# A change to a kernel

A Trainium2 kernel in Tile. Each change is traced through the code before it is run; then its result is given, and at the end why.

## The inputs

The reference program's inputs, by name, type and shape:

~~~text
x: float32 [4, 1024, 1024]
fside_BxSxS_0: float32 [4, 1024, 1024]
cond_512: float32 [4, 256]
L0_cond_w: float32 [1024]
L0_cond_u: float32 [1024]
L0_ffn_weight: float32 [1024, 1024]
L0_ffn_bias: float32 [1024]
~~~

## The kernel

This version passes the check below.

~~~python
from contextlib import ExitStack
import math
import concourse.bass as bass
import concourse.tile as tile
from concourse import mybir
from concourse.masks import make_identity
from concourse._compat import with_exitstack
F32 = mybir.dt.float32
F32R = mybir.dt.float32r
AF = mybir.ActivationFunctionType
ALU = mybir.AluOpType
AX = mybir.AxisListType
E30 = math.exp(30.0)
G_MIN = 2.0**-40
F32_MAX = 3.4028234663852886e38
@with_exitstack
def kernel_body(
    ctx: ExitStack,
    tc: tile.TileContext,
    x: bass.AP,
    kv: bass.AP,
    time_emb: bass.AP,
    w: bass.AP,
    u: bass.AP,
    weight: bass.AP,
    bias: bass.AP,
    out: bass.AP,
):
    nc = tc.nc
    P = 128
    B, T, C = x.shape
    TD = time_emb.shape[1]
    NT = T // P
    NC = C // P
    H = 512
    NH = T // H
    PER = H // P
    const = ctx.enter_context(tc.tile_pool(name="const", bufs=1))
    gpool = ctx.enter_context(tc.tile_pool(name="gpool", bufs=3 * NC))
    rows = ctx.enter_context(tc.tile_pool(name="rows", bufs=2))
    gate_rows = ctx.enter_context(tc.tile_pool(name="gate_rows", bufs=3))
    resid = ctx.enter_context(tc.tile_pool(name="resid", bufs=2))
    work = ctx.enter_context(tc.tile_pool(name="work", bufs=2))
    eu_pool = ctx.enter_context(tc.tile_pool(name="eu_pool", bufs=3))
    own = ctx.enter_context(tc.tile_pool(name="own", bufs=2))
    den_pool = ctx.enter_context(tc.tile_pool(name="den_pool", bufs=3))
    num_pool = ctx.enter_context(tc.tile_pool(name="num_pool", bufs=3))
    ps_c = ctx.enter_context(tc.tile_pool(name="ps_c", bufs=1, space=bass.MemoryType.PSUM))
    ps_k = ctx.enter_context(tc.tile_pool(name="ps_k", bufs=1, space=bass.MemoryType.PSUM))
    ps_g = ctx.enter_context(tc.tile_pool(name="ps_g", bufs=1, space=bass.MemoryType.PSUM))
    ps_o = ctx.enter_context(tc.tile_pool(name="ps_o", bufs=2, space=bass.MemoryType.PSUM))
    ps_t = ctx.enter_context(tc.tile_pool(name="ps_t", bufs=1, space=bass.MemoryType.PSUM))
    k_rows = {}
    sg_rows = {}
    x_res = {}
    x_pairs = {}
    k_ps = {}
    sg_ps = {}
    dens = {}
    nums = {}
    eus = {}
    euks = {}
    gated = {}
    inits = {}
    prods = {}
    z_sb = {}
    turned = {}
    w_rows = {}
    def log_exp_tables():
        nc.scalar.preload_act_table_set("natural_log_exp_and_others")
    def column_block(t, g):
        b, cc = divmod(g, NC)
        return t[b, :, cc * P : (cc + 1) * P].rearrange("(n p) c -> p n c", p=P)
    def load_k(g):
        t = rows.tile([P, NT, P], F32, tag="k_rows", name=f"k_rows_{g}")
        nc.sync.dma_start(out=t, in_=column_block(kv, g))
        k_rows[g] = t
    def load_gate(g):
        t = gate_rows.tile([P, NT, P], F32, tag="sg_rows", name=f"sg_rows_{g}")
        nc.sync.dma_start(out=t, in_=column_block(x, g))
        sg_rows[g] = t
    def act_gate(g):
        nc.scalar.activation(sg_rows[g], sg_rows[g], AF.Sigmoid)
    def group(q):
        b, r = divmod(q, NH * NC)
        h, oc = divmod(r, NC)
        return b, h, oc
    def pair_of(t, q):
        b, h, oc = group(q)
        return t[b, h * H : (h + 1) * H, oc * P : (oc + 2) * P].rearrange(
            "(n p) c -> p n c", p=P
        )
    def hold(q, t):
        x_pairs[q] = t
        x_res[q], x_res[q + 1] = t[:, :, :P], t[:, :, P:]
    def stage(q):
        t = resid.tile([P, PER, 2 * P], F32, tag="x_res", name=f"staged_{q}")
        hold(q, t)
    def store(q):
        nc.sync.dma_start(out=pair_of(out, q), in_=x_pairs[q])
    def add_x(b, n):
        rows = slice(2 * n * P, 2 * (n + 1) * P)
        nc.gpsimd.dma_start(
            out=out[b, rows, :], in_=x[b, rows, :], accum_op=ALU.add, max_dma_last_dim=8192
        )
    def column(tag, *shape):
        return const.tile([P, *shape], F32, tag=tag, name=tag)
    ident = column("ident", P)
    make_identity(nc, ident)
    setup = own.tile([P, T], F32, tag="euk", name="setup")
    ub_rows = setup[: 2 * NC, :P]
    w_channels = setup[:NC, H : H + P]
    ones = setup[:B, P : 2 * P]
    emb = setup[:B, 2 * P : 2 * P + TD]
    tf_col = const.tile([B, 1], F32, tag="tf_col", name="tf_col")
    tf_diag = const.tile([B, B], F32, tag="tf_diag", name="tf_diag")
    wub = column("wub", 3, NC)
    bias_col = wub[:, 2, :]
    half = column("half", B)
    neg_s = column("neg_s", B)
    ew = column("ew", NC)
    dec0 = column("dec0", NC)
    decay = column("decay", B, NC)
    gain = column("gain", B, NC)
    inv_g = column("inv_g", B, NC)
    ln_g = column("ln_g", B, NC)
    u_g = column("u_g", B, NC)
    top = column("top", B, NC)
    floor = column("floor", B, NC)
    bank = ps_c.tile([P, H], F32, tag="bank", name="bank")
    decay_ps = bank[:, : B * NC].rearrange("p (b n) -> p b n", n=NC)
    edge = column("edge", B, NC)
    def scalars_of_batches():
        nc.vector.memset(ones, 1.0)
        nc.vector.tensor_reduce(tf_col, emb, AX.X, ALU.add)
        nc.scalar.activation(tf_col, tf_col, AF.Exp, scale=-1.0)
        nc.vector.tensor_scalar(tf_col, tf_col, 1.0, F32_MAX, ALU.add, ALU.min)
        nc.vector.reciprocal(tf_col, tf_col)
        nc.vector.tensor_scalar(tf_diag, ident[:B, :B], tf_col, None, ALU.mult)
    def spread_tf():
        tf = ps_t.tile([P, B], F32, tag="turned", name="tf")
        nc.tensor.matmul(tf, ones, tf_diag, start=True, stop=True)
        return tf
    def decay_of_channels(wub_ps):
        nc.tensor.transpose(wub_ps[:, :NC], w_channels, ident[:NC, :NC])
        nc.vector.tensor_copy(wub[:, 0, :], wub_ps[:, :NC])
        nc.scalar.activation(ew, wub[:, 0, :], AF.Exp)
        nc.scalar.activation(dec0, ew, AF.Exp, scale=-1.0)
    def others_of_channels(wub_ps):
        ub = wub_ps[:, NC : 3 * NC]
        nc.tensor.transpose(ub, ub_rows, ident[: 2 * NC, : 2 * NC])
        nc.scalar.copy(wub[:, 1:, :], ub.rearrange("p (i n) -> p i n", n=NC))
    def over_batches(t):
        return t.unsqueeze(1).to_broadcast([P, B, NC])
    def scalars_of_both(tf):
        nc.vector.tensor_scalar(half, tf, 0.5, 0.5, ALU.mult, ALU.add)
        nc.vector.tensor_mul(
            decay, over_batches(dec0), half.unsqueeze(2).to_broadcast([P, B, NC])
        )
        nc.vector.tensor_copy(decay_ps, decay)
        nc.gpsimd.tensor_scalar(gain, decay, -1.0, 1.0, ALU.mult, ALU.add)
        nc.gpsimd.tensor_scalar(edge, decay, 1.0, None, ALU.add)
        nc.gpsimd.tensor_mul(gain, gain, edge)
        nc.gpsimd.tensor_scalar(gain, gain, G_MIN, None, ALU.max)
    def scalars_of_own_terms():
        nc.scalar.activation(ln_g, gain, AF.Ln)
        nc.gpsimd.tensor_sub(u_g, over_batches(wub[:, 1, :]), ln_g)
        nc.vector.reciprocal(inv_g, gain)
        nc.gpsimd.tensor_scalar(top, inv_g, E30, None, ALU.mult)
        nc.gpsimd.tensor_mul(edge, decay, inv_g)
        nc.gpsimd.tensor_scalar(floor, inv_g, 1e-8, None, ALU.mult)
    def scalars_needed_late(tf):
        nc.vector.tensor_scalar(neg_s, tf, -0.2, -0.8, ALU.mult, ALU.add)
        nc.gpsimd.tensor_scalar(neg_s, neg_s, 1.0 / C, None, ALU.mult)
    wT = const.tile([P, NC, C], F32R, tag="wT", name="wT")
    alpha = const.tile([P, NC], F32, tag="alpha", name="alpha")
    out_scale = column("out_scale", B, NC)
    shift = const.tile([P, 1], F32, tag="shift", name="shift")
    def load_weight(oc):
        wr = resid.tile([P, C], F32, tag="x_res", name=f"w_rows_{oc}")
        nc.sync.dma_start(out=wr, in_=weight[oc * P : (oc + 1) * P, :])
        w_rows[oc] = wr
    def prepare_weight(oc):
        wr = w_rows[oc]
        for h in range(NC // PER):
            tr = ps_o.tile([P, PER, P], F32, tag="po", name=f"wtr_{oc}_{h}")
            for j in range(PER):
                ic = h * PER + j
                nc.tensor.transpose(tr[:, j, :], wr[:, ic * P : (ic + 1) * P], ident)
            nc.scalar.activation(
                wT[:, h * PER : (h + 1) * PER, oc * P : (oc + 1) * P],
                tr,
                AF.Sign,
                scale=2.0**100,
                bias=shift,
            )
        nc.scalar.activation(wr, wr, AF.Abs, accum_out=alpha[:, oc : oc + 1])
    def out_scales():
        for b in range(B):
            nc.scalar.activation(
                out_scale[:, b, :], alpha, AF.Copy, scale=neg_s[:, b : b + 1]
            )
    def pe_transpose_k(g):
        kT = ps_k.tile([P, T], F32, tag="kT", name=f"kT_{g}")
        for s in range(NT):
            nc.tensor.transpose(kT[:, s * P : (s + 1) * P], k_rows[g][:, s, :], ident)
        k_ps[g] = kT
    def pe_transpose_gate(g):
        t = ps_g.tile([P, T], F32, tag="sgT", name=f"sgT_{g}")
        for s in range(NT):
            nc.tensor.transpose(t[:, s * P : (s + 1) * P], sg_rows[g][:, s, :], ident)
        sg_ps[g] = t
    def act_exponentials(g):
        b, cc = divmod(g, NC)
        den = den_pool.tile([P, T], F32, tag="den", name=f"den_{g}")
        nc.scalar.activation(den, k_ps[g], AF.Exp)
        dens[g] = den
    def act_own_exponentials(g):
        b, cc = divmod(g, NC)
        eu = eu_pool.tile([P, T], F32, tag="eu", name=f"eu_{g}")
        nc.scalar.activation(eu, k_ps[g], AF.Exp, bias=u_g[:, b, cc : cc + 1])
        eus[g] = eu
    halves = [slice(h * H, (h + 1) * H) for h in range(NH)]
    first_parts = [slice(0, H // 2), slice(H // 2, H), slice(H, T)]
    first_rows = []
    first_ps = []
    def load_first_k():
        for i, ts in enumerate(first_parts):
            t = rows.tile([P, NT, P], F32, tag="k_rows", name="k_rows_0") if i == 0 else (
                eu_pool.tile([P, NT, P], F32, tag="eu", name=f"k_rows_0_{i}")
            )
            blocks = slice(ts.start // P, ts.stop // P)
            nc.sync.dma_start(out=t[:, blocks, :], in_=column_block(kv, 0)[:, blocks, :])
            first_rows.append(t)
            if i == 0:
                nc.sync.dma_start(out=emb, in_=time_emb)
    def pe_transpose_first_k(i):
        ts = first_parts[i]
        pool, tag = (ps_k, "kT") if i == 2 else (ps_o, "po")
        t = pool.tile([P, ts.stop - ts.start], F32, tag=tag, name=f"kT_0_{i}")
        for j in range(ts.start // P, ts.stop // P):
            at = j * P - ts.start
            nc.tensor.transpose(t[:, at : at + P], first_rows[i][:, j, :], ident)
        first_ps.append(t)
    def act_first_exponentials(i):
        if i == 0:
            dens[0] = den_pool.tile([P, T], F32, tag="den", name="den_0")
        nc.scalar.activation(dens[0][:, first_parts[i]], first_ps[i], AF.Exp)
    def first_numerator(i):
        ts = first_parts[i]
        if i == 0:
            nums[0] = num_pool.tile([P, T], F32, tag="num", name="num_0")
        num = nums[0]
        nc.vector.scalar_tensor_tensor(
            num[:, ts], dens[0][:, ts], E30, first_ps[i], ALU.min, ALU.mult
        )
        nc.vector.tensor_tensor_scan(
            num[:, ts],
            decay_ps[:, 0, :1].to_broadcast([P, ts.stop - ts.start]),
            num[:, ts],
            num[:, ts.start - 1 : ts.start] if i else 0.0,
            ALU.mult,
            ALU.add,
        )
    def first_own_terms():
        eu = eu_pool.tile([P, T], F32, tag="eu", name="eu_0")
        euk = own.tile([P, T], F32, tag="euk", name="euk_0")
        eus[0], euks[0] = eu, euk
        for i, ts in enumerate(first_parts):
            nc.scalar.activation(eu[:, ts], first_ps[i], AF.Exp, bias=u_g[:, 0, :1])
            nc.vector.scalar_tensor_tensor(
                euk[:, ts], eu[:, ts], top[:, 0, :1], first_ps[i], ALU.min, ALU.mult
            )
    def pool_clamp(g):
        nc.gpsimd.tensor_scalar(dens[g], dens[g], E30, 0.0, ALU.min, ALU.max)
    def dve_numerator_terms(g):
        num = num_pool.tile([P, T], F32, tag="num", name=f"num_{g}")
        nc.vector.scalar_tensor_tensor(num, dens[g], E30, k_ps[g], ALU.min, ALU.mult)
        nums[g] = num
    def dve_own_terms(g):
        b, cc = divmod(g, NC)
        euk = own.tile([P, T], F32, tag="euk", name=f"euk_{g}")
        nc.vector.scalar_tensor_tensor(
            euk, eus[g], top[:, b, cc : cc + 1], k_ps[g], ALU.min, ALU.mult
        )
        euks[g] = euk
    def decay_row(g):
        b, cc = divmod(g, NC)
        return decay_ps[:, b, cc : cc + 1].to_broadcast([P, T])
    def forward(g, t):
        nc.vector.tensor_tensor_scan(t, decay_row(g), t, 0.0, ALU.mult, ALU.add)
    def act_edge(g, t, which):
        b, cc = divmod(g, NC)
        init = work.tile([P, 1], F32, tag=which, name=f"{which}_{g}")
        nc.scalar.activation(
            init, t[:, T - 1 :], AF.Copy, scale=edge[:, b, cc : cc + 1]
        )
        inits[g, which] = init
    def backward(g, t, which):
        back = t[:, ::-1]
        nc.vector.tensor_tensor_scan(
            back, decay_row(g), back, inits[g, which], ALU.mult, ALU.add
        )
    def dma_own_numerator(g):
        nc.gpsimd.dma_start(out=nums[g], in_=euks[g], accum_op=ALU.add)
    def dve_denominator(g, ts=slice(0, T)):
        b, cc = divmod(g, NC)
        nc.vector.scalar_tensor_tensor(
            dens[g][:, ts], eus[g][:, ts], top[:, b, cc : cc + 1], dens[g][:, ts],
            ALU.min, ALU.add,
        )
    def floor_den(g, ts=slice(0, T), engine=nc.gpsimd):
        b, cc = divmod(g, NC)
        engine.tensor_scalar(
            dens[g][:, ts], dens[g][:, ts], F32_MAX, floor[:, b, cc : cc + 1],
            ALU.min, ALU.max,
        )
    def act_log(g, ts=slice(0, T)):
        b, cc = divmod(g, NC)
        nc.scalar.activation(
            eus[g][:, ts], dens[g][:, ts], AF.Ln, scale=gain[:, b, cc : cc + 1]
        )
    def act_reciprocal(g, ts=slice(0, T)):
        b, cc = divmod(g, NC)
        rec = eus[g][:, ts]
        nc.scalar.activation(
            rec, rec, AF.Exp, scale=-1.0, bias=ln_g[:, b, cc : cc + 1]
        )
    def den_product(g, ts=slice(0, T), engine=nc.gpsimd):
        engine.tensor_mul(dens[g][:, ts], dens[g][:, ts], eus[g][:, ts])
    def num_product(g, ts=slice(0, T), engine=nc.gpsimd):
        engine.tensor_mul(nums[g][:, ts], nums[g][:, ts], eus[g][:, ts])
    def dve_newton_gate(g, ts=slice(0, T)):
        den = dens[g][:, ts]
        nc.vector.scalar_tensor_tensor(
            den, den, -2.0, sg_ps[g][:, ts], ALU.add, ALU.mult
        )
    def gated_product(g, ts=slice(0, T), engine=nc.gpsimd):
        engine.tensor_mul(nums[g][:, ts], dens[g][:, ts], nums[g][:, ts])
    def act_hi(g, h):
        t = gpool.tile([P, 2, H], F32R, tag="gated", name=f"gated_{g}_{h}")
        nc.scalar.copy(t[:, 0, :], nums[g][:, h * H : (h + 1) * H])
        gated[divmod(g, NC) + (h,)] = t
    def lo_part(g, h, engine=nc.gpsimd):
        t = gated[divmod(g, NC) + (h,)]
        engine.tensor_sub(
            t[:, 1, :], nums[g][:, h * H : (h + 1) * H], t[:, 0, :].bitcast(F32)
        )
    def pe_product(q, blocks):
        b, h, oc = group(q)
        if q not in prods:
            prods[q] = ps_o.tile([P, H], F32, tag="po", name=f"po_{q}")
        for cc in blocks:
            for i in range(2):
                nc.tensor.matmul(
                    prods[q],
                    wT[:, cc, oc * P : (oc + 1) * P],
                    gated[b, cc, h][:, i, :],
                    start=(cc == 0 and i == 0),
                    stop=(cc == NC - 1 and i == 1),
                )
    def act_scale(q):
        b, h, oc = group(q)
        one = slice(oc, oc + 1)
        z = work.tile([P, H], F32, tag="z", name=f"z_{q}")
        nc.scalar.activation(
            z, prods[q], AF.Identity, scale=out_scale[:, b, one], bias=bias_col[:, one]
        )
        z_sb[q] = z
    def pe_turn(q):
        t = ps_t.tile([P, PER, P], F32, tag="turned", name=f"turned_{q}")
        for s in range(PER):
            nc.tensor.transpose(t[:, s, :], z_sb[q][:, s * P : (s + 1) * P], ident)
        turned[q] = t
    wide = {}
    x_rows = {}
    last = B - 1
    def load_x_rows(n, pool, tag):
        t = pool.tile([P, C], F32, tag=tag, name=f"x_rows_{n}")
        nc.sync.dma_start(out=t, in_=x[last, n * P : (n + 1) * P, :])
        x_rows[n] = t
    alpha_of_rows = const.tile([NC, P], F32, tag="alpha_of_rows", name="alpha_of_rows")
    alpha_dram = nc.dram_tensor("alpha_of_last", (C,), F32, kind="Internal").ap()
    def store_alpha():
        t = ps_t.tile([NC, P], F32, tag="turned", name="alpha_turned")
        nc.tensor.transpose(t, out_scale[:, last, :], ident)
        nc.scalar.copy(alpha_of_rows, t)
        nc.sync.dma_start(
            out=alpha_dram.rearrange("(n p) -> n p", p=P), in_=alpha_of_rows
        )
    def load_along_rows(pool, tag, name, values):
        t = pool.tile([P, C], F32, tag=tag, name=name)
        nc.sync.dma_start(out=t, in_=values.unsqueeze(0).to_broadcast([P, C]))
        return t
    def open_wide(n, part):
        if n == 2:
            wide[2, 0] = ps_t.tile([P, H], F32, tag="turned", name="wide_t")
            wide[2, 1] = bank
        elif n in (0, 3, 5):
            pool, tag = (ps_g, "sgT") if n == 3 else (ps_k, "kT")
            t = pool.tile([P, 2, H], F32, tag=tag, name=f"wide_{n}")
            wide[n, 0], wide[n, 1] = t[:, 0, :], t[:, 1, :]
        else:
            t = ps_o.tile([P, H], F32, tag="po", name=f"wide_{n}_{part}")
            wide[n, part] = t
    def pe_wide_columns(t, n, cols, blocks):
        h, s = divmod(n, PER)
        for cc in blocks:
            for i in range(2):
                nc.tensor.matmul(
                    t,
                    gated[last, cc, h][:, i, s * P : (s + 1) * P],
                    wT[:, cc, cols],
                    start=(cc == 0 and i == 0),
                    stop=(cc == NC - 1 and i == 1),
                )
    def pe_wide_product(n, part, blocks):
        if (n, part) not in wide:
            open_wide(n, part)
        pe_wide_columns(wide[n, part], n, columns(part), blocks)
    def dve_add_bias(n):
        nc.vector.tensor_add(x_rows[n], x_rows[n], bias_rows)
    def columns(part):
        return slice(part * H, (part + 1) * H)
    def leave_columns(ps, n, cols):
        width = cols.stop - cols.start
        t = work.tile([P, width], F32, tag="z", name=f"wide_{n}_{cols.start}")
        nc.vector.tensor_mul(t, ps, alpha_rows[:, cols])
        xs = x_rows[n][:, cols]
        nc.vector.tensor_add(xs, xs, t)
    def leave_wide(n, part):
        leave_columns(wide[n, part], n, columns(part))
    def store_wide(n, part):
        rows = out[last, n * P : (n + 1) * P, columns(part)]
        nc.sync.dma_start(out=rows, in_=x_rows[n][:, columns(part)])
    def finish_wide(n):
        dve_add_bias(n)
        nc.sync.dma_start(out=out[last, n * P : (n + 1) * P, :], in_=x_rows[n])
    def act_leave(q):
        if q % 2 == 0:
            stage(q)
        nc.scalar.copy(x_res[q], turned[q])
        if q % 2 == 1:
            store(q - 1)
    steps = B * NC
    lag = NC + 1
    front, back = range(NC // 2), range(NC // 2, NC)
    parts = {g: [[] for _ in range(5)] for g in range(steps)}
    late = {g: [] for g in range(steps)}
    groups = NH * NC
    def pieces(qs):
        return [(q, part) for q in qs for part in (front, back)]
    def fill(g, part, items):
        for i, piece in enumerate(items):
            ahead, at = divmod(part + i, 5)
            parts[g + ahead][at].append(piece)
    for g in range(lag, 2 * NC + 1):
        for part, piece in enumerate(pieces((2 * (g - lag), 2 * (g - lag) + 1))):
            parts[g][part].append(piece)
    q, g = groups, 2 * NC
    fill(g, 4, pieces(range(q, 2 * q)))
    parts[g + 1][0] = [(q, range(NC // 2, NC - 1))]
    parts[g + 1][1].insert(0, (q, range(NC - 1, NC)))
    q, g = 2 * groups, 3 * NC
    for i in range(2):
        parts[g - 1][2 + i].append((q + i, front))
        parts[g][1 + i].append((q + i, range(NC // 2, NC - 1)))
        late[g + 1].append((q + i, range(NC - 1, NC)))
    for part, piece in enumerate(pieces((q + 2, q + 3))):
        parts[g + 1][1 + part].append(piece)
    fill(g + 2, 0, pieces(range(q + 4, q + groups)))
    adds = {g: [] for g in range(steps + 1)}
    for b in range(B - 1):
        for n in range(NT // 2):
            adds[min((b + 2) * NC + 2 * n, steps)].append((b, n))
    with tc.manual_schedule():
        nc.scalar.dma_start(out=w_channels, in_=w.rearrange("(n c) -> n c", c=P))
        log_exp_tables()
        load_first_k()
        for i, v in enumerate((u, bias)):
            nc.gpsimd.dma_start(
                out=ub_rows[i * NC : (i + 1) * NC, :],
                in_=v.rearrange("(n c) -> n c", c=P),
            )
        load_k(1)
        load_gate(0)
        load_gate(1)
        nc.vector.memset(shift, 2.0**-60)
        wub_ps = ps_g.tile([P, T], F32, tag="sgT", name="wub_ps")
        scalars_of_batches()
        decay_of_channels(wub_ps)
        pe_transpose_first_k(0)
        tf = spread_tf()
        act_first_exponentials(0)
        scalars_of_both(tf)
        pe_transpose_first_k(1)
        act_first_exponentials(1)
        pe_transpose_first_k(2)
        act_first_exponentials(2)
        others_of_channels(wub_ps)
        first_numerator(0)
        first_numerator(1)
        scalars_of_own_terms()
        first_numerator(2)
        first_own_terms()
        scalars_needed_late(tf)
        fresh, ready, scaled, leaving = [], [], [], []
        def product(pieces):
            for q, blocks in pieces:
                pe_product(q, blocks)
                if blocks[-1] == NC - 1:
                    fresh.append(q)
        def done():
            while fresh:
                ready.append(fresh.pop(0))
        def scale():
            while ready:
                scaled.append(ready.pop(0))
                act_scale(scaled[-1])
        def turn():
            if scaled:
                leaving.append(scaled.pop(0))
                pe_turn(leaving[-1])
        def leave():
            if leaving:
                act_leave(leaving.pop(0))
        for g in range(steps):
            b, cc = divmod(g, NC)
            final = g == steps - 1
            if g + 2 < steps:
                load_k(g + 2)
                load_gate(g + 2)
            else:
                load_x_rows(g + 2 - steps, rows, "k_rows")
                load_x_rows(g + 4 - steps, gate_rows, "sg_rows")
            if g < NC:
                load_weight(g)
            if final:
                alpha_rows = load_along_rows(den_pool, "den", "alpha_rows", alpha_dram)
            if g > 0:
                dve_denominator(g - 1)
                dma_own_numerator(g - 1)
            for i in adds[g]:
                add_x(*i)
            if final:
                done()
            scale()
            done()
            if g > 1:
                act_hi(g - 2, 0)
                act_hi(g - 2, 1)
            product(parts[g][0])
            if final:
                pe_wide_product(1, 1, range(NC - 3))
            turn()
            if g > 0:
                floor_den(g - 1)
            if g > 0 and g % 2:
                act_log(g - 1)
            pool_clamp(g)
            if g > 1:
                lo_part(g - 2, 0)
                lo_part(g - 2, 1)
            product(late[g][:2])
            if late[g]:
                done()
            if g > 0:
                forward(g, nums[g])
            act_edge(g, nums[g], "edge_num")
            if g > 0 and g % 2 == 0:
                act_log(g - 1)
            if g > 0:
                act_reciprocal(g - 1)
                den_product(g - 1)
            if g > 0:
                dve_own_terms(g)
            scale()
            done()
            leave()
            if 1 <= g <= NC:
                prepare_weight(g - 1)
            if g == NC:
                out_scales()
            if not final:
                pe_transpose_k(g + 1)
                product(late[g][2:])
                act_exponentials(g + 1)
                act_own_exponentials(g + 1)
            scale()
            product(parts[g][1])
            turn()
            if final:
                for part in range(2):
                    pe_wide_product(1, part, range(NC - 3, NC - 2))
                pe_wide_product(0, 0, range(NC - 2))
            backward(g, nums[g], "edge_num")
            if final:
                dma_own_numerator(g)
            if g > 0:
                num_product(g - 1)
            forward(g, dens[g])
            act_edge(g, dens[g], "edge_den")
            leave()
            done()
            scale()
            if final:
                pe_wide_product(2, 0, range(NC - 2))
            product(parts[g][2])
            if g > 0:
                dve_newton_gate(g - 1)
            if g > 0 and not final:
                gated_product(g - 1)
            gates = (g + 1, g + 2) if cc % 2 == 1 and not final else ()
            if g == 0:
                gates = (0, 1)
            for i in gates:
                act_gate(i)
            if gates:
                log_exp_tables()
            pe_transpose_gate(g)
            product(parts[g][3])
            turn()
            if parts[g][4]:
                done()
            product(parts[g][4])
            if g == steps - 2:
                pe_wide_product(1, 0, range(NC - 3))
            if final:
                gate = num_pool.tile([P, T], F32, tag="num", name="gate_of_last")
                nc.scalar.copy(gate, sg_ps[g])
                sg_ps[g] = gate
                pe_wide_product(0, 1, range(NC - 2))
            leave()
            backward(g, dens[g], "edge_den")
            if not final:
                dve_numerator_terms(g + 1)
            if g == NC:
                store_alpha()
        g = steps - 1
        bias_rows = load_along_rows(own, "euk", "bias_rows", bias)
        load_x_rows(4, gate_rows, "sg_rows")
        for i in adds[steps]:
            add_x(*i)
        for i in ((2, 1), (3, 0), (3, 1)):
            pe_wide_product(*i, range(NC - 2))
        for ts in halves:
            dve_denominator(g, ts)
        for ts in halves:
            floor_den(g, ts, nc.vector)
            act_log(g, ts)
        for ts in halves:
            act_reciprocal(g, ts)
        gated_product(g - 1, engine=nc.vector)
        for h in range(NH):
            act_hi(g - 1, h)
        for h, ts in enumerate(halves):
            den_product(g, ts, nc.vector)
            num_product(g, ts, nc.vector)
            dve_newton_gate(g, ts)
            gated_product(g, ts, nc.vector)
            act_hi(g, h)
            lo_part(g - 1, h, nc.vector)
            lo_part(g, h, nc.vector)
        for n in range(5, NT):
            load_x_rows(n, eu_pool, "eu")
        waiting = [(n, part) for n in range(4) for part in range(2)]
        for i in waiting:
            pe_wide_product(*i, range(NC - 2, NC))
        for i in waiting:
            leave_wide(*i)
        biased = iter((0, 4, 1, 5, 2, 6, 3))
        for n in range(4, NT - 1):
            for part in range(2):
                pe_wide_product(n, part, range(NC))
                if n != 5:
                    leave_wide(n, part)
                    finish_wide(next(biased))
            for part in range(2 if n == 5 else 0):
                leave_wide(n, part)
                finish_wide(next(biased))
        dve_add_bias(NT - 1)
        finish_wide(next(biased))
        n = NT - 1
        for cols, pool, tag in (
            (slice(0, H), ps_o, "po"),
            (slice(H, 3 * H // 2), ps_o, "po"),
            (slice(3 * H // 2, C), ps_k, "kT"),
        ):
            bank_of = pool.tile([P, cols.stop - cols.start], F32, tag=tag, name=f"last_{cols.start}")
            pe_wide_columns(bank_of, n, cols, range(NC))
            leave_columns(bank_of, n, cols)
            nc.sync.dma_start(
                out=out[last, n * P : (n + 1) * P, cols], in_=x_rows[n][:, cols]
            )
_INS = [
    'x', 'fside_BxSxS_0', 'cond_512', 'L0_cond_w', 'L0_cond_u', 'L0_ffn_weight', 'L0_ffn_bias'
]
_OUTS = [((4, 1024, 1024), 'float32')]
def kernel(**inputs):
    import numpy as _np
    import concourse.bacc as _bacc
    import concourse.tile as _tile
    from concourse import mybir as _mybir
    from concourse.bass_utils import run_bass_kernel_spmd as _run
    nc = _bacc.Bacc("TRN2", target_bir_lowering=False, num_devices=1)
    arrays, args = {}, []
    for name in _INS:
        a = _np.ascontiguousarray(inputs[name])
        arrays[f"in_{name}_dram"] = a
        args.append(nc.dram_tensor(f"in_{name}_dram", a.shape, _mybir.dt.from_np(a.dtype), kind="ExternalInput").ap())
    for i, (shape, dtype) in enumerate(_OUTS):
        dt = _mybir.dt.from_np(_np.dtype(dtype))
        args.append(nc.dram_tensor(f"out_{i}_dram", shape, dt, kind="ExternalOutput").ap())
    with _tile.TileContext(nc) as tc:
        kernel_body(tc, *args)
    r = _run(nc, [arrays], core_ids=[0])
    got = tuple(r.results[0][f"out_{i}_dram"] for i in range(len(_OUTS)))
    return got[0]
~~~

## The check

Each version is built for the chip and then run in the instruction-level simulator with its race detector on. The run must end, and the outputs must be finite and agree with the reference within bounds. A version can fail by a data race, a semaphore race, a deadlock, NaN or inf, wrong values, a read of memory that it has not written, or a refusal by the build. The simulator fills memory that was never written with NaN and refuses most reads of bytes that still belong to an earlier tile. Tile gives a tile its slot at its first write; tiles of one tag take their slots in the order in which the code first writes them, while other ready work may be reordered; a deadlock over slots is found when the kernel is built.

## Change 1, to the kernel above

~~~diff
--- before.py
+++ after.py
@@ -48,8 +48,7 @@
     ps_c = ctx.enter_context(tc.tile_pool(name="ps_c", bufs=1, space=bass.MemoryType.PSUM))
     ps_k = ctx.enter_context(tc.tile_pool(name="ps_k", bufs=1, space=bass.MemoryType.PSUM))
     ps_g = ctx.enter_context(tc.tile_pool(name="ps_g", bufs=1, space=bass.MemoryType.PSUM))
-    ps_o = ctx.enter_context(tc.tile_pool(name="ps_o", bufs=2, space=bass.MemoryType.PSUM))
-    ps_t = ctx.enter_context(tc.tile_pool(name="ps_t", bufs=1, space=bass.MemoryType.PSUM))
+    ps_o = ctx.enter_context(tc.tile_pool(name="ps_o", bufs=3, space=bass.MemoryType.PSUM))
     k_rows = {}
     sg_rows = {}
     x_res = {}
@@ -138,7 +137,7 @@
         nc.vector.reciprocal(tf_col, tf_col)
         nc.vector.tensor_scalar(tf_diag, ident[:B, :B], tf_col, None, ALU.mult)
     def spread_tf():
-        tf = ps_t.tile([P, B], F32, tag="turned", name="tf")
+        tf = ps_o.tile([P, B], F32, tag="po", name="tf")
         nc.tensor.matmul(tf, ones, tf_diag, start=True, stop=True)
         return tf
     def decay_of_channels(wub_ps):
@@ -368,7 +367,7 @@
         )
         z_sb[q] = z
     def pe_turn(q):
-        t = ps_t.tile([P, PER, P], F32, tag="turned", name=f"turned_{q}")
+        t = ps_o.tile([P, PER, P], F32, tag="po", name=f"turned_{q}")
         for s in range(PER):
             nc.tensor.transpose(t[:, s, :], z_sb[q][:, s * P : (s + 1) * P], ident)
         turned[q] = t
@@ -382,7 +381,7 @@
     alpha_of_rows = const.tile([NC, P], F32, tag="alpha_of_rows", name="alpha_of_rows")
     alpha_dram = nc.dram_tensor("alpha_of_last", (C,), F32, kind="Internal").ap()
     def store_alpha():
-        t = ps_t.tile([NC, P], F32, tag="turned", name="alpha_turned")
+        t = ps_o.tile([NC, P], F32, tag="po", name="alpha_turned")
         nc.tensor.transpose(t, out_scale[:, last, :], ident)
         nc.scalar.copy(alpha_of_rows, t)
         nc.sync.dma_start(
@@ -394,7 +393,7 @@
         return t
     def open_wide(n, part):
         if n == 2:
-            wide[2, 0] = ps_t.tile([P, H], F32, tag="turned", name="wide_t")
+            wide[2, 0] = ps_o.tile([P, H], F32, tag="po", name="wide_t")
             wide[2, 1] = bank
         elif n in (0, 3, 5):
             pool, tag = (ps_g, "sgT") if n == 3 else (ps_k, "kT")
@@ -462,13 +461,13 @@
     parts[g + 1][0] = [(q, range(NC // 2, NC - 1))]
     parts[g + 1][1].insert(0, (q, range(NC - 1, NC)))
     q, g = 2 * groups, 3 * NC
-    for i in range(2):
+    for i in range(3):
         parts[g - 1][2 + i].append((q + i, front))
-        parts[g][1 + i].append((q + i, range(NC // 2, NC - 1)))
+        parts[g][i].append((q + i, range(NC // 2, NC - 1)))
         late[g + 1].append((q + i, range(NC - 1, NC)))
-    for part, piece in enumerate(pieces((q + 2, q + 3))):
+    for part, piece in enumerate(pieces((q + 3, q + 4))):
         parts[g + 1][1 + part].append(piece)
-    fill(g + 2, 0, pieces(range(q + 4, q + groups)))
+    fill(g + 2, 0, pieces(range(q + 5, q + groups)))
     adds = {g: [] for g in range(steps + 1)}
     for b in range(B - 1):
         for n in range(NT // 2):
~~~

### Trace

1. The hunks, in order.
 - Pools: `ps_t` (one slot) goes and `ps_o` grows from two slots to three.
 - `spread_tf`: `tf` moves to tag "po".
 - `pe_turn`: `turned_q` moves to tag "po".
 - `store_alpha`: `alpha_turned` moves to tag "po".
 - `open_wide`: `wide_t` moves to tag "po".
 - Schedule of batch 2: three products (q = 32, 33, 34) instead of two are started early. Their middle pieces move from `parts[g][1 + i]` to `parts[g][i]`. The following pieces begin at 35 and the fill begins at 37.

2. PSUM space. B = 4 and T = C = 1024, so NT = 8, NC = 8, H = 512, NH = 2, PER = 4, steps = 32. `ps_c` takes 1 bank, `ps_k` 2 ([P, 1024] fp32 is 4 KiB), `ps_g` 2 and `ps_o` 3, which makes 8. The Trainium skill's PSUM page gives 8 banks of 2 KiB per partition, so the pools fit exactly.

3. Setup. Does `tf` on "po" starve the first transposes? Order of first writes: `kT_0_0`, `tf`, `kT_0_1`. The third part of k uses `ps_k`. That is three tiles in three slots. `tf` is last read in `scalars_needed_late`, and `first_ps` in `first_own_terms`, both before the loop. The next "po" tile is `wtr_0_0` at g = 1. Closed by that count.

4. `alpha_turned` at g = 8: the last `wtr` tiles have been read by their Sign activations, and products only start at g = 9 (lag = 9). Its shape is below one bank, and `nc.scalar.copy(alpha_of_rows, t)` follows the transpose. Slots are free.

5. Steady turns for batches 0 and 1. At g = 10, p0 writes q2 while q1 is unscaled; the mid-iteration `scale()` frees q1; the turn after p1 adds `turned_1` beside q2; `leave()` frees it. At g = 22, p4 writes q31 beside q30 and `turned_29`: three tiles, the maximum, and `leave()` follows. Before the change there were at most two products and one turned tile, so three slots cover the same set.

6. Could the three held products of batch 2 lock out a turn? The batch 1 fill puts (31, back) in `parts[23][0]`. At g = 23, q31 finishes in p0; `turned_30` is written and left; the scale before p1 takes q31; the turn after p1 writes `turned_31`; the leave follows. Then p2, p3 and p4 write q32, q33 and q34 into three free slots. At g = 24 nothing is in `scaled`, so no turn asks for a slot.

7. At g = 25 `late[25][:2]` finishes 32 and 33, and `done()` and `scale()` free both. `late[25][2:]` finishes 34. p1 writes q35 (34 and 35 live) and the turn adds `turned_32`: three. It leaves, then 34 is scaled into z, for which `z_32` has already been turned. p3 writes q36 with 35 live, and `turned_33` makes three. At g = 26 scale frees 35, p0 writes 37 beside 36, and `turned_34` makes three. No cycle here.

8. The tail. The fill of 37..47 has 22 pieces, from `parts[26][0]` to `parts[30][1]`. q47 ends at g = 30 p1, is scaled before p2 and turned after p3. `wide_1_0` is then written beside `turned_47`, which leaves. At g = 31 `wide_1_1` and `wide_t` bring the count to three, and no turn is pending. The slots hold up; `leave_wide` frees them before n = 4 opens new ones.

9. Now the operands of the moved pieces. `parts[24][i]` for i = 0 is `(32, range(4, 7))` in part 0. `group(32)` gives b = 2, h = 0, oc = 0, so the matmuls read `gated[2, 4..6, 0]`, made from g = 20, 21, 22. Each is read twice, with `gated[b, cc, h][:, i, :]` for i = 0 and i = 1.

10. Are both halves of `gated_22_0` written by then? At g = 24 the code runs `act_hi(g - 2, 0)`, which creates that tile and writes only `t[:, 0, :]`. Next is `product(parts[g][0])`. Only afterwards, past `turn()`, `floor_den` and `pool_clamp`, comes `lo_part(g - 2, 0)`, which writes `t[:, 1, :]`. For cc = 6, i = 1 the matmul therefore reads the low half before any write to it in the code.

11. Does the existing use of part 0 show otherwise? `parts[17][0]` is `(16, range(4, 7))`, reading g = 12..14 of batch 1. There `lo_part(14)` ran in iteration 16. Batch 2 starts one iteration earlier in its own cycle: at g = 24 the newest tile is 22, and cc = 6 is that newest one. Before the change the earliest of these pieces sat in part 1, after `lo_part(22)`. The move crosses that line.

12. What does the read meet? Dependencies follow the traced order, so the matmul gets no wait on the later `lo_part`; the later write instead waits for the matmul as a write after a read. `gpool` has 3 * NC = 24 slots and two tiles per g. `gated_22_0` is tile number 44 and reuses a slot that an earlier tile held, so its low half still carries that tile's bytes. The simulator refuses such a read.

13. The other moved pieces: q33 in part 1 and q34 in part 2 come after `lo_part(22)`. `late[25]` reads cc = 7, which is g = 23, after `lo_part(23)` at g = 25. The fronts at g = 23 read g = 16..19, long complete. These close.

14. Weighing: no space fault and no slot cycle appears. The low half of `gated_22_0` is read on every schedule before its writer, which is certain and comes at g = 24. The forecast is a read of memory that still holds another tile's data; wrong sums would be the consequence if it were not refused.

Verdict before the run: it reads memory that it has not written, or goes out of bounds (chance of passing: 4 in 100).

### Result

The version read memory that it had not written, or went out of bounds.

~~~text
RuntimeError: Attempt to read data for sbuf tensor gated_22_0_2513 (id: 331) accessed memory that's potentially conflicting with
  - gated_12_0_1345 (line 340, id: 197)
~~~

## Trying a fix

Steps 10 to 12 found this fault. The refused tile in the message, `gated_22_0_2513`, is the cc = 6 operand of `(32, range(4, 7))` in `parts[24][0]`; the bytes conflicting with `gated_12_0_1345` are its still unwritten low half. The index `parts[g][i]` set it off.

~~~diff
--- before.py
+++ after.py
@@ -464,5 +464,5 @@
     for i in range(3):
         parts[g - 1][2 + i].append((q + i, front))
-        parts[g][i].append((q + i, range(NC // 2, NC - 1)))
+        parts[g][1 + i].append((q + i, range(NC // 2, NC - 1)))
         late[g + 1].append((q + i, range(NC - 1, NC)))
     for part, piece in enumerate(pieces((q + 3, q + 4))):
~~~

The middle pieces of 32, 33 and 34 now run in parts 1, 2 and 3 of g = 24, all after `lo_part(22, 0)`, so both halves are written. The three products stay held in three slots from g = 23 to g = 25, and no turn falls between. From g = 25 on, at most three "po" tiles and two z tiles are live. The remaining risk is a later fault that the refused read hid. Chance of passing: 93 in 100.

The patched version passed the check.

The run confirms that the order of the middle pieces was the fault and that the three-slot "po" pool builds and passes with it mended; the patched version was not run on a chip. The patch cures it: for q = 32 both halves are written above the read. It gives up only the earlier parts for the middle pieces, which now stand in parts 1 to 3. The three early products stay. The run tested the pool hunks only together.

## Why change 1 failed

The rule is the check's own: the simulator refuses most reads of bytes that still belong to an earlier tile. Tile orders accesses as traced, so a read gets no wait on a write that the code places after it. In the original kernel `parts[g][1 + i]` protected these lines, since its first piece ran in part 1, below both `lo_part` calls.

On a chip (not run) the matmul would add another tile's low part into q = 32, so the harm is real; the size of the error is not shown.

The trace in hindsight. Step 10 decided it, by placing `act_hi`, `product(parts[g][0])` and `lo_part` in order, with step 12 supplying the missing wait and the reused slot. Recounts agree: 1 + 2 + 2 + 3 = 8 banks; `gated_22_0` is index 44 over 24 slots; the fill's 22 pieces run from `parts[26][0]` to `parts[30][1]`. Step 12 left the earlier tile unnamed, and the message supplies it. The patched version keeps the three-slot "po" pool and the three early products and passes, which agrees with steps 2 to 8. Step 13 cleared the other moved pieces, and no second fault showed in the run.

To carry over. When a product is moved to an earlier point of a software pipeline, check for its newest input tile that every part it reads, here both the high and the low half, is written above the new point.
